# A change to a kernel

A Trainium2 kernel in raw Bass. Each change is traced through the code before it is run; then its result is given, and at the end why.

## The inputs

The reference program's inputs, by name, type and shape:

~~~text
L0_attn_x: float32 [16, 512, 256]
L0_attn_ln1_g: float32 [256]
L0_attn_ln1_b: float32 [256]
L0_attn_ln2_g: float32 [256]
L0_attn_ln2_b: float32 [256]
L0_attn_W_qkv: float32 [256, 768]
L0_attn_W_O: float32 [256, 256]
L0_attn_b_O: float32 [256]
L0_attn_W_ug: float32 [256, 384]
L0_attn_b_ug: float32 [384]
L0_attn_B_w: float32 [256, 128]
L0_attn_A: float32 [128]
L0_attn_C_w: float32 [128, 256]
L0_attn_mlp_W1: float32 [256, 1024]
L0_attn_mlp_b1: float32 [1024]
L0_attn_mlp_W2: float32 [1024, 256]
L0_attn_mlp_b2: float32 [256]
L0_ffn_gate_w: float32 [256, 8]
L0_ffn_dense_1_w: float32 [8, 1024, 256]
L0_ffn_dense_1_b: float32 [8, 1024]
L0_ffn_dense_2_w: float32 [8, 256, 512]
L0_ffn_dense_2_b: float32 [8, 256]
L0_c: float32 [16, 256]
L0_wmod: float32 [256, 1536]
~~~

## The kernel

This version passes the check below. Parts that the changes do not touch are left out, as marked.

~~~python
import math
from contextlib import ExitStack
import concourse.bass as bass
from concourse import mybir
ALU = mybir.AluOpType
ACT = mybir.ActivationFunctionType
AX = mybir.AxisListType
F32 = mybir.dt.float32
F16 = mybir.dt.float16
BF16 = mybir.dt.bfloat16
I32 = mybir.dt.int32
U32 = mybir.dt.uint32
P = 128
D = 256
KD = D // P
L = 512
TT = L // P
# ... lines 18 to 25 left out
E = 8
F = 512
FC = F // P
# ... lines 29 to 35 stand in the diff
BLANK = 3 * ROWS
class Counter:
    def __init__(self, sem, per):
        self.sem, self.per = sem, per
    def at(self, i, n):
        return max(i * self.per + n, 0) if isinstance(i, int) else i * self.per + n
# ... lines 42 to 44 left out
    def sb(self, name, shape, dt=F32):
        return self.ctx.enter_context(self.nc.sbuf_tensor(self.phase + name, shape, dt))
    def ps(self, name, shape, dt=F32):
        return self.ctx.enter_context(self.nc.psum_tensor(self.phase + name, shape, dt))
    def counter(self, name, per=1):
        return Counter(self.ctx.enter_context(self.nc.semaphore(self.phase + name)), per)
def wait_alone(eng, sem, value, passed):
    eng.wait_ge(sem, value).then_inc(passed.sem, 1)
def seed_inverse_root(dve, sig, i, n, var, v, y):
    dve.tensor_scalar(v, var, EPS, None, ALU.add).then_inc(sig.sem, 1)
    dve.wait_ge(sig.sem, sig.at(i, n + 1))
    dve.tensor_scalar(y.bitcast(I32), v.bitcast(I32), 1, None, ALU.logical_shift_right).then_inc(sig.sem, 1)
    dve.wait_ge(sig.sem, sig.at(i, n + 2))
    dve.tensor_scalar(y.bitcast(I32), y.bitcast(I32), -1.0, float(0x5F3759DF), ALU.mult, ALU.add
                      ).then_inc(sig.sem, 1)
def refine_inverse_root(pool, sig, i, n, v, y, a, passed):
    for _ in range(3):
        for op in (lambda: pool.tensor_tensor(a, y, y, ALU.mult),
                   lambda: pool.tensor_tensor(a, a, v, ALU.mult),
                   lambda: pool.tensor_scalar(a, a, -0.5, 1.5, ALU.mult, ALU.add),
                   lambda: pool.tensor_tensor(y, y, a, ALU.mult)):
            op().then_inc(sig.sem, 1)
            n += 1
            wait_alone(pool, sig.sem, sig.at(i, n), passed)
def inverse_root(dve, sig, i, var, v, y, a):
    n = 0
    steps = [lambda: dve.tensor_scalar(v, var, EPS, None, ALU.add),
             lambda: dve.tensor_scalar(y.bitcast(I32), v.bitcast(I32), 1, None, ALU.logical_shift_right),
             lambda: dve.tensor_scalar(y.bitcast(I32), y.bitcast(I32), -1.0, float(0x5F3759DF), ALU.mult, ALU.add),
             lambda: dve.tensor_scalar(v, v, -0.5, None, ALU.mult)]
    for _ in range(3):
        steps += [lambda: dve.tensor_tensor(a, y, y, ALU.mult),
                  lambda: dve.tensor_tensor(a, a, v, ALU.mult),
                  lambda: dve.scalar_tensor_tensor(out=y, in0=a, scalar=1.5, in1=y, op0=ALU.add, op1=ALU.mult)]
    for step in steps:
        step().then_inc(sig.sem, 1)
        n += 1
        dve.wait_ge(sig.sem, sig.at(i, n))
# ... lines 83 to 86 left out
class Startup:
    def __init__(self, nc, ctx, din, w, scratch, out, n_rows, banks):
        self.din, self.w, self.scratch, self.out, self.n_rows, self.pm = din, w, scratch, out, n_rows, banks
        self.NB = din["cT"].shape[2]
# ... lines 91 to 100 left out
        self.cT = m.sb("cT", [P, KD, self.NB])
        self.th = m.sb("th", [P, KD, self.NB])
        self.sc = m.sb("sc", [P, KD, self.NB])
        self.mod = m.sb("mod", [self.NB, 6 * D])
# ... lines 105 to 110 left out
        self.parts = m.sb("parts", [1, 3, 3, D], BF16)
# ... lines 112 to 126 stand in the diff
        self.made = m.counter("made")
# ... lines 128 to 136 left out
    def load_modulation(self, act):
        act.dma_start(self.cT[:], self.din["cT"]).then_inc(self.c_in.sem, 16)
        src = self.din["wmod"].rearrange("(k p) n -> p k n", p=P)
# ... lines 140 to 142 left out
    def load_job(self, sp, j):
        _, src, plus = self.jobs[j]
# ... lines 145 to 147 left out
    def load_vectors(self, sp):
        w, din = self.w, self.din
        for dst, src in ((w["g1"], din["ln1_g"]), (w["b1"], din["ln1_b"]), (w["bu"], din["b_u"]), (w["A"], din["A"]),
                         (w["g2"], din["ln2_g"]), (w["b2"], din["ln2_b"]), (w["mb1"], din["mlp_b1"])):
# ... lines 152 to 156 left out
        sp.dma_start(self.scratch["mod"][:, 0:2 * D], self.mod[:, 0:2 * D]).then_inc(self.mod_out.sem, 16)
    def store_rest(self, sp):
        sp.wait_ge(self.mod_sb.sem, 13)
        sp.dma_start(self.scratch["mod"][:, 2 * D:], self.mod[:, 2 * D:]).then_inc(self.mod_out.sem, 16)
# ... lines 161 to 169 left out
    def store_blanks(self, sp):
        sp.wait_ge(self.blanked.sem, 3)
        queue, out, xs = self.scratch["queue"], self.out, self.scratch["xs"]
        sp.dma_start(queue.rearrange("(p n) d -> p n d", n=BLANK), self.blank[0:queue.shape[0] // BLANK, :, :]
                     ).then_inc(self.blank_out.sem, 16)
        for dst, width in ((xs, 2 * D), (out, D)):
            sp.dma_start(dst[self.n_rows:self.n_rows + ROWS, :].rearrange("(r p) d -> p r d", p=P),
# ... lines 177 to 183 stand in the diff
            act.wait_ge(self.summed.sem, 1)
# ... lines 185 to 187 left out
    def low_part(self, eng, j, done):
        dst = self.jobs[j][0]
# ... lines 190 to 196 stand in the diff
                last = pe.matmul(self.pm[n][0:self.NB, :], self.sc[:, k, :], self.wmod[:, k, n * 512:(n + 1) * 512],
# ... lines 198 to 208 stand in the diff
    def raise_scale(self, dve, half, done):
        scale_ = self.mod[:, (3 * half + 1) * D:(3 * half + 2) * D]
        dve.wait_ge(self.mod_sb.sem, done)
        dve.tensor_scalar(scale_, scale_, 1.0, None, ALU.add).then_inc(self.mod_sb.sem, 1)
    def floor_gate(self, dve, half, done):
        gate_ = self.mod[:, (3 * half + 2) * D:(3 * half + 3) * D]
        dve.wait_ge(self.mod_sb.sem, done)
        dve.tensor_scalar(self.sgn[:], gate_, 0.0, 2.0, ALU.is_ge, ALU.mult).then_inc(self.mod_sb.sem, 1)
        dve.tensor_scalar(self.neg[:], gate_, -1.0, None, ALU.mult).then_inc(self.mod_sb.sem, 1)
        dve.wait_ge(self.mod_sb.sem, done + 2)
# ... lines 219 to 230 left out
    def add_drive(self, dve):
        src = self.stage[2]
# ... lines 233 to 251 left out
    def constants(self, pool):
        n = 0
        def step(ins):
            nonlocal n
            n += 1
            ins.then_inc(self.filled.sem, 1)
            pool.wait_ge(self.filled.sem, n)
        step(pool.memset(self.w["identf"][:], 1.0))
        step(pool.affine_select(out=self.w["identf"][:], in_=self.w["identf"][:], compare_op=ALU.is_equal, fill=0.0,
                                base=0, pattern=[[-1, P]], channel_multiplier=1))
# ... lines 262 to 288 left out
        step(pool.affine_select(out=self.w["pick"][:], in_=self.w["pick"][:], compare_op=ALU.is_equal, fill=0.0,
                                base=0, pattern=[[-1, 4], [0, P]], channel_multiplier=1))
        step(pool.memset(self.w["before"][:], 1.0))
        step(pool.affine_select(out=self.w["before"][:], in_=self.w["before"][:], compare_op=ALU.is_gt, fill=0.0,
                                base=0, pattern=[[1, P]], channel_multiplier=-1))
# ... lines 294 to 302 left out
        pool.sem_inc(self.made.sem, 1)
    def blanks(self, pool):
        pool.memset(self.zeros[:], 0.0).then_inc(self.blanked.sem, 1)
        pool.memset(self.blank[:], 0.0).then_inc(self.blanked.sem, 1)
# ... lines 307 to 325 stand in the diff
        xTh, xTl, V, mx = (w[n] for n in ("xTh", "xTl", "V", "mx"))
        Kt = m.sb("Kt", [P, 2, 2, L], F16)
        Kz = w["Kz"]
        drv = m.sb("drv", [P, L])
        st = m.sb("st", [P, L])
        sth = m.sb("sth", [P, L], F16)
        stl = m.sb("stl", [P, L], F16)
        prob = m.sb("prob", [P, 2, PAIRS * P])
        rden = m.sb("rden", [P, 2, KD, WIN])
        on = m.sb("on", [P, 2, KD, WIN])
# ... lines 336 to 342 stand in the diff
        pm = m.ps("pm", [P, 512])
        maxT = pm[:, 0:P // 2].bitcast(BF16)
        x_bank = k_bank = [sc[:, 0, :], sc[:, 1, :]]
        q_bank = [pj[:, 0, :], pj[:, 1, :]]
        drive_bank = sc[:, 2, :]
        v_bank = [sc[:, 3, :], pj[:, 0, :], pj[:, 1, :], pv[:]]
        gate_bank = [pj[:, 0, :], pj[:, 1, :]]
# ... lines 350 to 359 stand in the diff
        h_kept = m.counter("h_kept", 16)
        xT_mm = m.counter("xT_mm", 2)
# ... lines 362 to 391 left out
        gate_sb = m.counter("gate_sb", 2)
# ... lines 393 to 402 stand in the diff
        steps = range(NW + 3)
# ... lines 404 to 412 left out
        def _(sp):
# ... lines 414 to 416 left out
            def load_tile(b, t):
                sp.dma_start(x[:, t, :], din["x"][bass.ds(b, 1), t * P:(t + 1) * P, :].rearrange(
                    "a p d -> (a p) d")).then_inc(x_in.sem, 16)
# ... lines 420 to 425 stand in the diff
            def body(b, more):
                sp.wait_ge(k_lo.sem, k_lo.at(b, 2))
                for j in range(4):
                    r = slice(32 * j, 32 * j + 32)
# ... lines 430 to 432 left out
                sp.wait_ge(x1_sb.sem, x1_sb.at(b, 0))
# ... lines 434 to 440 left out
                for n, (part, t) in enumerate((("gate", 0), ("gate", 1), ("x", 0), ("gate", 2), ("x", 1), ("gate", 3),
# ... lines 442 to 446 left out
                    if part == "gate":
                        sp.dma_start(scratch["xs"][bass.ds(b * L + t * P, P), D:2 * D], gate
# ... lines 449 to 454 stand in the diff
                sp.dma_start(scratch["x1"][bass.ds(b, 1), :, :].rearrange("a (t p) d -> p (a t) d", p=P),
                             x1[:]).then_inc(x1_out.sem, 16)
# ... lines 457 to 468 left out
            body(0, True)
# ... lines 470 to 477 stand in the diff
        @block.tensor
        def _(pe):
            def transpose_x(b):
                pe.wait_ge(s_norm1.sem, s_norm1.at(b, 4))
                pe.wait_ge(maxed.sem, maxed.at(b, 0))
                for k in range(KD):
# ... lines 484 to 486 left out
                    last.then_inc(xT_mm.sem, 1)
# ... lines 488 to 655 left out
        def _(act):
            def affine(b):
                for k in range(KD):
                    act.wait_ge(xT_mm.sem, xT_mm.at(b, k + 1))
                    if k == 0:
                        act.wait_ge(xT_lo.sem, xT_lo.at(b, 0))
                    act.activation(xTf[:, k, :], x_bank[k], ACT.Identity, bias=w["b1"][:, k:k + 1],
                                   scale=w["g1"][:, k:k + 1]).then_inc(xT_f.sem, 1)
# ... lines 664 to 669 stand in the diff
                    act.copy(Kt[:, 0, c, :], k_bank[c]).then_inc(k_hi.sem, 1)
            def open_gates(b, u):
                act.wait_ge(gate_mm.sem, gate_mm.at(b, u + 1))
                if u == 0:
                    act.wait_ge(x1_sb.sem, x1_sb.at(b, 0))
                act.activation(mix[:, 2 * u:2 * u + 2, :].rearrange("p t d -> p (t d)"), gate_bank[u],
                               ACT.Tanh, scale=0.5).then_inc(gate_sb.sem, 1)
            def body(b, last):
# ... lines 678 to 691 left out
                for s in steps:
                    if 0 <= s - 1 < NW:
                        n = s - 1
                        act.wait_ge(k_scores.sem, k_scores.at(b, n + 1))
                        act.activation(prob[:, n % 2, :].rearrange("p (c j) -> p c j", c=2), sc[:, 2:4, :],
                                       ACT.Exp, scale=SCALE).then_inc(exped.sem, 1)
# ... lines 698 to 702 left out
                    if 0 <= s - 3 < NW:
# ... lines 704 to 709 stand in the diff
# ... lines 710 to 720 left out
# ... lines 721 to 735 stand in the diff
        def layer_norms(dve, b, part):
# ... lines 737 to 741 left out
            if part == 2:
                dve.wait_ge(xT_mm.sem, xT_mm.at(b, 0))
# ... lines 744 to 754 left out
        def _(dve):
# ... lines 756 to 760 left out
            def mix_tokens(b, t):
# ... lines 762 to 764 left out
                dve.scalar_tensor_tensor(out=mix[:, t, :], in0=mix[:, t, :], scalar=1.0, in1=out_bank[t][:, 0:D],
                                         op0=ALU.add, op1=ALU.mult).then_inc(gated.sem, 1)
# ... lines 767 to 770 left out
            def low_keys(b):
                for c in range(2):
                    dve.wait_ge(k_hi.sem, k_hi.at(b, c + 1))
# ... lines 774 to 779 stand in the diff
                for c in range(2):
                    dve.wait_ge(q_hi.sem, q_hi.at(b, 2 * c + 2))
                    for par in range(2):
                        dve.scalar_tensor_tensor(out=Ql[:, c, :, par, :], in0=by_window(q_bank[c]),
                                                 scalar=w["parity"][:, par:par + 1], in1=Qh[:, c, :, par, :],
                                                 op0=ALU.mult, op1=ALU.subtract).then_inc(q_lo.sem, 1)
                if not last:
                    layer_norms(dve, b + 1, 2)
                for s in steps:
# ... lines 789 to 799 left out
                    if 0 <= s - 3 < NW:
# ... lines 801 to 804 left out
                        if n > 1:
# ... lines 806 to 814 stand in the diff
                    if s == 0:
                        dve.wait_ge(drive_sb.sem, drive_sb.at(b, 1))
                        dve.wait_ge(st_lo.sem, st_lo.at(b, 0))
                        dve.tensor_tensor_scan(st[:], w["A"][:, 0:1].to_broadcast([P, L]), drv[:], 0.0, ALU.mult,
                                               ALU.add).then_inc(scanned.sem, 1)
# ... lines 820 to 825 left out
# ... lines 826 to 840 stand in the diff
                                      ALU.mult).then_inc(done.sem, 1)
# ... lines 842 to 845 left out
            dve.wait_ge(s_seed.sem, SEED)
# ... lines 847 to 854 left out
            for n, (i, op) in enumerate(((1, ALU.mult), (0, ALU.add))):
                src = nrm if i == 1 else h
# ... lines 857 to 861 left out
            dve.wait_ge(s_seed.sem, 2 * SEED)
# ... lines 863 to 871 left out
# ... lines 872 to 879 stand in the diff
                pool.tensor_tensor(h[:], nrm[:], shsc[:, 1:2, :].to_broadcast([P, TT, D]), ALU.mult
                                   ).then_inc(s_h.sem, 1)
                pool.wait_ge(s_h.sem, s_h.at(b, 1))
                pool.tensor_tensor(h[:], h[:], shsc[:, 0:1, :].to_broadcast([P, TT, D]), ALU.add
                                   ).then_inc(s_h.sem, 1)
            def body(b, last):
                if not last:
                    inverse_deviation(b + 1, 0)
# ... lines 888 to 905 stand in the diff
            start.constants(pool)
# ... lines 907 to 915 stand in the diff
HB = 4
POOLED = (0, 1, 2, 3)
def mlp(nc, din, w, x_w, scratch, out, NB, keep, capacity):
# ... lines 919 to 933 stand in the diff
        hd = [m.sb(n, [P, FMC, L], F16) for n in ("hidh", "hidl")]
        stage = m.sb("stage", [P, PIECE])
        piece = expert_pieces(din, x_w, stage)
        x2 = m.sb("x2", [P, TT, D])
        h2 = m.sb("h2", [P, TT, D])
# ... lines 939 to 957 left out
# ... lines 958 to 970 stand in the diff
# ... lines 971 to 980 left out
        s_h2 = m.counter("s_h2", TT)
# ... lines 982 to 1004 left out
        def half(ap, t):
            return ap[:, t % 2, 0:D]
        def rows_of(ap, b):
            return ap[bass.ds(b, 1), :, :].rearrange("a (t p) d -> p (a t) d", p=P)
        def token_rows(ap, b, lo, hi):
# ... lines 1010 to 1021 stand in the diff
                sp.wait_ge(x2_sb.sem, x2_sb.at(b, 0))
                sp.dma_start(xb[:], rows_of(scratch["x1"], b)).then_inc(xb_in.sem, 16)
                sp.dma_start(x[:], rows_of(din["x"], b)).then_inc(xb_in.sem, 16)
                sp.dma_start(ga[:], scratch["mod"][bass.ds(b, 1), 2 * D:3 * D].rearrange("a (i d) -> a i d", i=1)
                             .to_broadcast([P, 1, D])).then_inc(xb_in.sem, 16)
# ... lines 1027 to 1040 stand in the diff
                                            w["identf"][:])
                    last.then_inc(xT_mm.sem, 1)
# ... lines 1043 to 1111 left out
        def _(act):
# ... lines 1113 to 1117 left out
            def x_parts(b):
                for k in range(KD):
                    act.wait_ge(xT_mm.sem, xT_mm.at(b, k + 1))
                    act.activation(xTf[:, k, :], pj[:, k, :], ACT.Identity, bias=w["b2"][:, k:k + 1],
                                   scale=w["g2"][:, k:k + 1]).then_inc(xT_f.sem, 1)
# ... lines 1123 to 1168 left out
            act.wait_ge(x2_out.sem, 16 * NB)
# ... lines 1170 to 1214 stand in the diff
                dve.wait_ge(row_out.sem, row_out.at(a, 0))
                dve.wait_ge(hT_mm.sem, hT_mm.at(a, 0))
                dve.tensor_copy(rows[:, :, 0, :], h2[:]).then_inc(row_hi.sem, 1)
                dve.wait_ge(row_hi.sem, row_hi.at(a, 1))
                dve.tensor_tensor(rows[:, :, 1, :], h2[:], rows[:, :, 0, :], ALU.subtract).then_inc(row_lo.sem, 1)
            def choose(a):
                n = 0
                def step(ins, wait=True):
                    nonlocal n
                    ins.then_inc(route.sem, 1)
                    n += 1
                    if wait:
                        wait_alone(dve, route.sem, route.at(a, n), dve_passed)
# ... lines 1228 to 1240 left out
            def place(a):
# ... lines 1242 to 1261 left out
                for k, sign in ((0, 0.5), (1, -0.5)):
                    dve.tensor_scalar(entry[:, :, k, 1], gap[:], sign, 0.5, ALU.mult, ALU.add).then_inc(route.sem, 1)
                dve.wait_ge(counted.sem, counted.at(a, 1))
                dve.tensor_scalar(ids[:], ids[:], float(L), None, ALU.add).then_inc(counted.sem, 1)
# ... lines 1266 to 1271 left out
            def add_x1(b, t):
                if t == 0:
                    dve.wait_ge(xb_in.sem, xb_in.at(b, 48))
# ... lines 1275 to 1290 stand in the diff
                        dve.tensor_tensor(hd[1][:, c, :], hid[:, c % HB, :], hd[0][:, c, :], ALU.subtract
                                          ).then_inc(hid_lo.sem, 1)
                if behind >= 1:
# ... lines 1294 to 1303 left out
                if behind >= 2:
                    choose(b - 2)
                add_x1(b, 3)
                for n, (_, area, places) in enumerate(piece(b)):
# ... lines 1308 to 1321 stand in the diff
            for a in (NB - 2, NB - 1):
# ... lines 1323 to 1325 left out
        def _(pool):
            def send(a):
                wait_alone(pool, counted.sem, counted.at(a, 1), pool_passed)
                wait_alone(pool, route.sem, route.at(a, 20), pool_passed)
# ... lines 1330 to 1362 left out
def plan(nc, keep, capacity, n_tiles):
    with ExitStack() as ctx:
# ... lines 1365 to 1368 left out
        tile, ex, before, first = (row(n, n_tiles) for n in ("tile", "ex", "before", "first"))
# ... lines 1370 to 1404 left out
                lambda: dve.tensor_copy(keep["tiles"][:, 0, :], ex[:]),
                lambda: dve.tensor_copy(keep["tiles"][:, 1, :], first[:]),
# ... lines 1407 to 1410 left out
    half = FC // 2
# ... lines 1412 to 1451 left out
def experts(nc, w, x, keep, scratch, out, capacity, n_tiles):
# ... lines 1453 to 1458 left out
    with ExitStack() as ctx:
# ... lines 1460 to 1472 left out
        py = m.ps("py", [P, 2, 512])
# ... lines 1474 to 1483 left out
        passed = m.counter("passed")
# ... lines 1485 to 1499 left out
            return eng.value_load(keep["tiles"][0:1, 0, bass.ds(tile, 1)], min_val=0, max_val=E - 1)
        def row_of(eng, tile):
            return eng.value_load(keep["tiles"][0:1, 1, bass.ds(tile, 1)], min_val=0, max_val=last_row)
# ... lines 1503 to 1596 left out
        def _(dve):
            def body(tile, i, s):
# ... lines 1599 to 1608 left out
                def low(q):
# ... lines 1610 to 1670 left out
def program(nc, din, out, scratch, NB):
    capacity = NB * L + ROWS
    with ExitStack() as ctx:
        m = Memory(nc, ctx, "w_")
        w = {}
        keep = {"base": m.sb("base", [P, E]), "tiles": m.sb("tiles", [1, 2, n_tiles(NB)], I32)}
        def const(name, shape, dt=F32):
# ... lines 1678 to 1683 left out
        with ExitStack() as dense:
# ... lines 1685 to 1687 left out
            const("before", [P, P], BF16)
# ... lines 1689 to 1694 stand in the diff
                m = Memory(nc, mixer_only, "w_")
# ... lines 1696 to 1710 left out
                for name in ("xTh", "xTl"):
                    const(name, [P, KD, WIN + L], F16)
# ... lines 1713 to 1719 stand in the diff
                 "b1": m.sb("b1", [P, E, 2 * FC]), "b2": m.sb("b2", [P, E, D])}
            mlp(nc, din, w, x, scratch, out, NB, keep, capacity)
            plan(nc, keep, capacity, n_tiles(NB))
            expert_weights(nc, din, x, NB)
# ... lines 1724 to 1728 left out
    NB = a["x"].shape[0]
# ... lines 1730 to 1746 left out
def build(nc, arrays):
    NB = arrays["x"].shape[0]
    capacity = NB * L + ROWS
    din = {n: nc.dram_tensor(f"in_{n}", v.shape, mybir.dt.from_np(v.dtype), kind="ExternalInput").ap()
           for n, v in arrays.items()}
    out = nc.dram_tensor("out", (NB * L + ROWS, D), F32, kind="ExternalOutput").ap()
# ... lines 1753 to 1759 stand in the diff
# ... lines 1760 to 1764 left out
    NB = arrays["x"].shape[0]
# ... lines 1766 to 1768 left out
~~~

## The check

Each version is built for the chip and then run in the instruction-level simulator with its race detector on. The run must end, and the outputs must be finite and agree with the reference within bounds. A version can fail by a data race, a semaphore race, a deadlock, NaN or inf, wrong values, a read of memory that it has not written, or a refusal by the build. The simulator fills memory that was never written with NaN and refuses most reads of bytes that still belong to an earlier tile.

## Change 1, to the kernel above

~~~diff
--- before.py
+++ after.py
@@ -29,7 +29,7 @@
 EPS = 1e-5
 MASKED = -1e30
 SCALE = DH ** -0.5
-SEED, NEWTON = 3, 12
+SEED, NEWTON, SHIFT = 3, 12, 2
 ROOT = 13
 PIECE = 2 * F + FC // 2 * D
 ROWS = 256
@@ -112,15 +112,13 @@
         self.c_in = m.counter("c_in")
         self.b_in = m.counter("b_in")
         self.v_in = m.counter("v_in")
-        self.tanh_c = m.counter("tanh_c")
-        self.silu_c = m.counter("silu_c")
+        self.c_made = m.counter("c_made")
         self.mod_mm = m.counter("mod_mm")
         self.mod_sb = m.counter("mod_sb")
         self.mod_out = m.counter("mod_out")
         self.summed = m.counter("summed")
         self.high = m.counter("high")
         self.low = m.counter("low")
-        self.low_late = m.counter("low_late")
         self.grouped = m.counter("grouped")
         self.shaped = m.counter("shaped")
         self.filled = m.counter("filled")
@@ -177,7 +175,7 @@
                          self.zeros[:, :, 0:width]).then_inc(self.blank_out.sem, 16)
     def tanh(self, act):
         act.wait_ge(self.c_in.sem, 16)
-        act.activation(self.th[:], self.cT[:], ACT.Tanh, scale=0.5).then_inc(self.tanh_c.sem, 1)
+        act.activation(self.th[:], self.cT[:], ACT.Tanh, scale=0.5).then_inc(self.c_made.sem, 1)
     def high_part(self, act, j):
         dst, _, plus = self.jobs[j]
         if plus is not None:
@@ -190,7 +188,7 @@
         eng.wait_ge(self.high.sem, j + 1)
         eng.tensor_tensor(dst[1][:], self.stage[j][:], dst[0][:], ALU.subtract).then_inc(done.sem, 1)
     def modulation(self, pe):
-        pe.wait_ge(self.silu_c.sem, 2)
+        pe.wait_ge(self.c_made.sem, 3)
         for n in range(3):
             pe.wait_ge(self.mod_in[n].sem, 16)
             for k in range(KD):
@@ -198,11 +196,11 @@
                                  start=(k == 0), stop=(k == KD - 1))
             last.then_inc(self.mod_mm.sem, 1)
     def silu(self, dve):
-        dve.wait_ge(self.tanh_c.sem, 1)
+        dve.wait_ge(self.c_made.sem, 1)
         dve.scalar_tensor_tensor(out=self.sc[:], in0=self.th[:], scalar=1.0, in1=self.cT[:], op0=ALU.add,
-                                 op1=ALU.mult).then_inc(self.silu_c.sem, 1)
-        dve.wait_ge(self.silu_c.sem, 1)
-        dve.tensor_scalar(self.sc[:], self.sc[:], 0.5, None, ALU.mult).then_inc(self.silu_c.sem, 1)
+                                 op1=ALU.mult).then_inc(self.c_made.sem, 1)
+        dve.wait_ge(self.c_made.sem, 2)
+        dve.tensor_scalar(self.sc[:], self.sc[:], 0.5, None, ALU.mult).then_inc(self.c_made.sem, 1)
     def copy_modulation(self, dve, n):
         dve.wait_ge(self.mod_mm.sem, n + 1)
         dve.tensor_copy(self.mod[:, n * 512:(n + 1) * 512], self.pm[n][0:self.NB, :]).then_inc(self.mod_sb.sem, 1)
@@ -307,19 +305,20 @@
         pool.wait_ge(self.blanked.sem, 2)
         pool.iota(self.blank[:, :, 0:1].bitcast(I32), pattern=[[0, BLANK // ROWS], [1, ROWS]], base=self.n_rows,
                   channel_multiplier=0).then_inc(self.blanked.sem, 1)
-def mixer(nc, din, w, scratch, out, NB):
+def mixer(nc, din, w, keep, scratch, out, NB):
     with ExitStack() as ctx:
         m = Memory(nc, ctx, "mixer_")
         x = m.sb("x", [P, TT, D])
         shsc = m.sb("shsc", [P, 2, D])
-        nrm = m.sb("nrm", [P, TT, D])
+        nrm, x1 = keep["nrm"], keep["x1"]
         h = m.sb("h", [P, TT, D])
         hres = m.sb("hres", [P, TT, D])
-        stats = m.sb("stats", [P, TT, 6])
-        mv = m.sb("mv", [P, TT, 2])
-        ve = m.sb("ve", [P, TT])
-        rs = m.sb("rs", [P, TT])
-        nt = m.sb("nt", [P, TT])
+        stats = m.sb("stats", [P, 2 * TT, 6])
+        mv = m.sb("mv", [P, 2 * TT, 2])
+        ve = m.sb("ve", [P, 2 * TT])
+        rs = m.sb("rs", [P, 2 * TT])
+        nt = m.sb("nt", [P, 2 * TT])
+        off = m.sb("off", [P, TT])
         xTf = m.sb("xTf", [P, KD, L])
         Qh = m.sb("Qh", [P, 2, NW, 2, WIN], F16)
         Ql = m.sb("Ql", [P, 2, NW, 2, WIN], F16)
@@ -336,7 +335,6 @@
         oTh = m.sb("oTh", [P, 2, L], F16)
         oTl = m.sb("oTl", [P, 2, L], F16)
         mix = m.sb("mix", [P, TT, D])
-        x1 = m.sb("x1", [P, TT, D])
         sc = m.ps("sc", [P, 4, 512])
         pj = m.ps("pj", [P, 2, 512])
         pv = m.ps("pv", [P, 512])
@@ -350,10 +348,12 @@
         out_bank = [pm[:], sc[:, 2, :], sc[:, 3, :], pv[:]]
         x_in = m.counter("x_in", 16 * TT + 16)
         dve_passed, pool_passed = m.counter("dve_passed"), m.counter("pool_passed")
-        s_stats = m.counter("s_stats", 8)
-        s_aggr = m.counter("s_aggr", 8)
+        s_moments = m.counter("s_moments", 16)
+        x1_moments = m.counter("x1_moments", 8)
+        n1_sb = m.counter("n1_sb", TT)
+        n1_out, x1_out, n1_in = keep["n1_out"], keep["x1_out"], keep["n1_in"]
         s_seed = m.counter("s_seed", 2 * SEED)
-        s_rstd = m.counter("s_rstd", 2 * NEWTON)
+        s_rstd = m.counter("s_rstd", 2 * NEWTON + SHIFT)
         s_norm0 = m.counter("s_norm0", 4)
         s_h = m.counter("s_h", 2)
         s_norm1 = m.counter("s_norm1", 4)
@@ -393,10 +393,8 @@
         gated = m.counter("gated", TT)
         mixed = m.counter("mixed", TT)
         x1_sb = m.counter("x1_sb", TT)
-        x1_out = m.counter("x1_out", 16)
         gate_out = m.counter("gate_out", 16 * TT)
         h_first = m.counter("h_first")
-        root_first = m.counter("root_first")
         start = Startup(nc, ctx, din, w, scratch, out, NB * L, [pm[:], pv[:], sc[:, 3, :]])
         block = ctx.enter_context(nc.Block(no_gpsimd_drain=True))
         pvT = [bank[:, 0:2 * KD * WIN].rearrange("p (v g q) -> p v g q", v=2, g=KD) for bank in (pv, pj[:, 1, :])]
@@ -420,6 +418,9 @@
             def load_x(b):
                 for t in range(TT):
                     load_tile(b, t)
+            def store_n1(b, t):
+                sp.dma_start(scratch["n1"][bass.ds(b, 1), t * P:(t + 2) * P, :].rearrange("a (t p) d -> p (a t) d", p=P),
+                             x1[:, t:t + 2, :]).then_inc(n1_out.sem, 16)
             def load_modulation(b):
                 row = scratch["mod"][bass.ds(b, 1), 0:2 * D].rearrange("a (i d) -> a i d", i=2)
                 sp.dma_start(shsc[:], row.to_broadcast([P, 2, D])).then_inc(x_in.sem, 16)
@@ -449,6 +450,9 @@
                                      ).then_inc(gate_out.sem, 16)
                     elif more:
                         load_tile(b + 2, t)
+                    if n > 5 and not (isinstance(b, int) and b == 0):
+                        sp.wait_ge(n1_sb.sem, n1_sb.at(b - 1, 2 * n - 10))
+                        store_n1(b - 1, 2 * n - 12)
                 if more:
                     load_modulation(b + 2)
                 sp.wait_ge(x1_sb.sem, x1_sb.at(b, TT))
@@ -470,8 +474,10 @@
             with sp.Fori(1, NB - 2) as b:
                 body(b, True)
             body(NB - 2, False)
+            sp.wait_ge(xT_mm.sem, 2 * NB)
+            sp.wait_ge(n1_out.sem, n1_out.at(NB - 2, 0))
+            sp.dma_start(nrm[:], scratch["n1"][0, :, :].rearrange("(t p) d -> p t d", p=P)).then_inc(n1_in.sem, 16)
             body(NB - 1, False)
-            sp.wait_ge(x1_out.sem, 16 * NB)
             sp.wait_ge(start.blank_out.sem, 48)
             sp.wait_ge(start.v_in.sem, 16 * 7)
             sp.wait_ge(gate_out.sem, 16 * TT * NB)
@@ -664,6 +670,13 @@
                 for k in range(KD):
                     act.wait_ge(xT_f.sem, xT_f.at(b, k + 1))
                     act.copy(xTh[:, k, WIN:], xTf[:, k, :]).then_inc(xT_hi.sem, 1)
+            def normalize_x1(b, tiles):
+                done = (NB, NEWTON) if isinstance(b, int) and b == NB - 2 else (b + 2, 2 * NEWTON)
+                act.wait_ge(s_rstd.sem, s_rstd.at(done[0], done[1] + SHIFT))
+                act.wait_ge(x1_out.sem, x1_out.at(b + 1, 0))
+                for t in tiles:
+                    act.activation(x1[:, t, :], x1[:, t, :], ACT.Identity, bias=off[:, t:t + 1],
+                                   scale=rs[:, TT + t:TT + t + 1]).then_inc(n1_sb.sem, 1)
             def high_keys(b):
                 for c in range(2):
                     act.wait_ge(k_mm.sem, k_mm.at(b, c + 1))
@@ -704,6 +717,8 @@
                         n = s - 3
                         act.wait_ge(o_norm.sem, o_norm.at(b, n + 1))
                         act.copy(oTh[:, :, WIN * n:WIN * n + WIN], on[:, n % 2, :, :]).then_inc(oT_hi.sem, 1)
+                    if s in (6, 7) and not (isinstance(b, int) and b == 0):
+                        normalize_x1(b - 1, (2 * s - 12, 2 * s - 11))
                     if s == NW + 1 and not last:
                         affine(b + 1)
                 if not last:
@@ -721,15 +736,30 @@
             loop(act, body)
         def moments(dve, b, src, tiles):
             for t in tiles:
-                dve.bn_stats(stats[:, t, :], src[:, t, :]).then_inc(s_stats.sem, 1)
+                dve.bn_stats(stats[:, t, :], src[:, t, :]).then_inc(s_moments.sem, 1)
+        def columns_of(b, half):
+            return slice(TT if isinstance(b, int) and b == NB else 0,
+                         2 * TT if half == 1 and not (isinstance(b, int) and b < 2) else TT)
         def aggregate(dve, b, half):
-            wait_alone(dve, s_stats.sem, s_stats.at(b, 4 * half + 4), dve_passed)
+            if not (isinstance(b, int) and b == NB):
+                wait_alone(dve, s_moments.sem, s_moments.at(b, 8 * half + 4), dve_passed)
+                for t in range(TT):
+                    dve.bn_aggr(mv[:, t, :], stats[:, t, :]).then_inc(s_moments.sem, 1)
+                dve.wait_ge(s_moments.sem, s_moments.at(b, 8 * half + 8))
+            cols = columns_of(b, half)
+            if cols.stop > TT:
+                dve.wait_ge(x1_moments.sem, x1_moments.at(b - 1, 0))
+            seed_inverse_root(dve, s_seed, b, 0 if isinstance(b, int) and b == NB else SEED * half, mv[:, cols, 1], ve[:, cols], rs[:, cols])
+        def x1_stats(dve, b):
+            dve.wait_ge(x1_sb.sem, x1_sb.at(b + 1, 0))
             for t in range(TT):
-                dve.bn_aggr(mv[:, t, :], stats[:, t, :]).then_inc(s_aggr.sem, 1)
-            dve.wait_ge(s_aggr.sem, s_aggr.at(b, 4 * half + 4))
-            seed_inverse_root(dve, s_seed, b, SEED * half, mv[:, :, 1], ve[:], rs[:])
+                dve.bn_stats(stats[:, TT + t, :], x1[:, t, :]).then_inc(x1_moments.sem, 1)
+        def x1_mean(dve, b):
+            dve.wait_ge(x1_moments.sem, x1_moments.at(b, 4))
+            for t in range(TT):
+                dve.bn_aggr(mv[:, TT + t, :], stats[:, TT + t, :]).then_inc(x1_moments.sem, 1)
         def normalize(dve, b, src, half, done):
-            dve.wait_ge(s_rstd.sem, s_rstd.at(b, NEWTON * (half + 1)))
+            dve.wait_ge(s_rstd.sem, s_rstd.at(b, NEWTON + half * (NEWTON + SHIFT)))
             for t in range(TT):
                 dve.tensor_scalar(nrm[:, t, :], src[:, t, :], mv[:, t, 0:1], rs[:, t:t + 1], ALU.subtract,
                                   ALU.mult).then_inc(done.sem, 1)
@@ -774,6 +804,7 @@
                     dve.tensor_tensor(Kt[:, 1, c, :], k_bank[c], Kt[:, 0, c, :], ALU.subtract
                                       ).then_inc(k_lo.sem, 1)
             def body(b, last):
+                first = isinstance(b, int) and b == 0
                 if not last:
                     layer_norms(dve, b + 1, 0)
                     layer_norms(dve, b + 1, 1)
@@ -806,9 +837,16 @@
                             dve.wait_ge(oT_lo.sem, oT_lo.at(b, n - 1))
                         dve.tensor_tensor(on[:, n % 2, :, :], pvT[n % 2][:, 0, :, :], rden[:, n % 2, :, :],
                                           ALU.mult).then_inc(o_norm.sem, 1)
+                    if not first:
+                        if s == 1:
+                            x1_stats(dve, b - 1)
+                        if s == 2:
+                            x1_mean(dve, b - 1)
                     if not last:
                         for part in NORMS.get(s, ()):
                             layer_norms(dve, b + 1, part)
+                    elif s == 3:
+                        aggregate(dve, NB, 1)
                     if s < NW:
                         dve.wait_ge(maxT_mm.sem, maxT_mm.at(b, s + 1))
                         dve.tensor_copy(w["shift"][:, s % 2, :], maxT).then_inc(maxT_sb.sem, 1)
@@ -826,15 +864,16 @@
                 if not last:
                     low_keys(b + 1)
             def refine(half):
-                n = 10 * half
+                n = NEWTON * half
                 for step in [lambda: dve.tensor_scalar(ve[:], ve[:], -0.5, None, ALU.mult)] + 3 * [
                         lambda: dve.tensor_tensor(nt[:], rs[:], rs[:], ALU.mult),
                         lambda: dve.tensor_tensor(nt[:], nt[:], ve[:], ALU.mult),
                         lambda: dve.scalar_tensor_tensor(out=rs[:], in0=nt[:], scalar=1.5, in1=rs[:], op0=ALU.add,
                                                          op1=ALU.mult)]:
-                    step().then_inc(root_first.sem, 1)
+                    step().then_inc(s_rstd.sem, 1)
                     n += 1
-                    dve.wait_ge(root_first.sem, n)
+                    dve.wait_ge(s_rstd.sem, n)
+                dve.sem_inc(s_rstd.sem, NEWTON + (SHIFT if half else 0) - 10)
             def normalize_first(src, done):
                 for t in range(TT):
                     dve.tensor_scalar(nrm[:, t, :], src[:, t, :], mv[:, t, 0:1], rs[:, t:t + 1], ALU.subtract,
@@ -872,8 +911,17 @@
         @block.gpsimd
         def _(pool):
             def inverse_deviation(b, half):
-                pool.wait_ge(s_seed.sem, s_seed.at(b, SEED * (half + 1)))
-                refine_inverse_root(pool, s_rstd, b, NEWTON * half, ve[:], rs[:], nt[:], pool_passed)
+                done = 0 if isinstance(b, int) and b == NB else half
+                pool.wait_ge(s_seed.sem, s_seed.at(b, SEED * (done + 1)))
+                cols = columns_of(b, half)
+                refine_inverse_root(pool, s_rstd, b, NEWTON * done, ve[:, cols], rs[:, cols], nt[:, cols], pool_passed)
+                if cols.stop > TT:
+                    n = NEWTON * (done + 1)
+                    pool.tensor_tensor(off[:], mv[:, TT:, 0], rs[:, TT:], ALU.mult).then_inc(s_rstd.sem, 1)
+                    wait_alone(pool, s_rstd.sem, s_rstd.at(b, n + 1), pool_passed)
+                    pool.tensor_scalar(off[:], off[:], -1.0, None, ALU.mult).then_inc(s_rstd.sem, 1)
+                elif half == 1:
+                    pool.sem_inc(s_rstd.sem, SHIFT)
             def modulate(b):
                 pool.wait_ge(s_norm0.sem, s_norm0.at(b, 4))
                 pool.wait_ge(h_kept.sem, h_kept.at(b, 0))
@@ -888,18 +936,17 @@
                     modulate(b + 1)
                 pool.wait_ge(st_hi.sem, st_hi.at(b, 1))
                 pool.tensor_tensor(stl[:], st[:], sth[:], ALU.subtract).then_inc(st_lo.sem, 1)
-                if not last:
-                    inverse_deviation(b + 1, 1)
-                else:
+                inverse_deviation(NB if last else b + 1, 1)
+                if last:
                     for j in range(6, 9):
-                        start.low_part(pool, j, start.low_late)
+                        start.low_part(pool, j, start.low)
                 for n in range(NW):
                     tok = slice(WIN * n, WIN * n + WIN)
                     pool.wait_ge(oT_hi.sem, oT_hi.at(b, n + 1))
                     pool.tensor_tensor(oTl[:, :, tok], on[:, n % 2, :, :], oTh[:, :, tok], ALU.subtract
                                        ).then_inc(oT_lo.sem, 1)
                 pool.wait_ge(h_kept.sem, h_kept.at(b, 16))
-                pool.wait_ge(x1_out.sem, x1_out.at(b, 0))
+                pool.wait_ge(n1_out.sem, n1_out.at(b, 0))
                 for t in range(TT):
                     pool.wait_ge(mixed.sem, mixed.at(b, t + 1))
                     pool.tensor_tensor(x1[:, t, :], mix[:, t, :], hres[:, t, :], ALU.add).then_inc(x1_sb.sem, 1)
@@ -907,9 +954,8 @@
             start.split_rows(pool)
             start.blanks(pool)
             pool.wait_ge(h_first.sem, 8)
-            pool.wait_ge(root_first.sem, 20)
+            pool.wait_ge(s_rstd.sem, 2 * NEWTON + SHIFT)
             pool.sem_inc(s_h.sem, 2)
-            pool.sem_inc(s_rstd.sem, 2 * NEWTON)
             loop(pool, body)
 ROUTE = 20
 GATE_TOP = 9.0 / (1.0 + math.exp(-1.702 * 9.0))
@@ -919,15 +965,14 @@
     assert NB <= 2 * E
     with ExitStack() as ctx:
         m = Memory(nc, ctx, "mlp_")
-        xa = m.sb("xa", [P, TT, D])
         xb = m.sb("xb", [P, TT, D])
         x = m.sb("x", [P, TT, D])
         ga = m.sb("ga", [P, 1, D])
         shsc = m.sb("shsc", [P, 2, D])
-        nrm = m.sb("nrm", [P, TT, D])
-        stats = m.sb("stats", [P, 2, TT, 6])
-        mv = m.sb("mv", [P, 2, TT, 2])
-        ve, rs, nt = (m.sb(n, [P, 2, TT]) for n in ("ve", "rs", "nt"))
+        nrm, x1 = keep["nrm"], keep["x1"]
+        stats = m.sb("stats", [P, TT, 6])
+        mv = m.sb("mv", [P, TT, 2])
+        ve, rs, nt = (m.sb(n, [P, TT]) for n in ("ve", "rs", "nt"))
         xTf = m.sb("xTf", [P, KD, L])
         xT = [m.sb(n, [P, KD, L], F16) for n in ("xTh", "xTl")]
         hid = m.sb("hid", [P, HB, L])
@@ -958,13 +1003,12 @@
         pg = m.ps("pg", [P, 512])
         pp = m.ps("pp", [P, 512])
         base = keep["base"]
-        xa_in = m.counter("xa_in", 16)
+        n1_in, n1_out, x1_out = keep["n1_in"], keep["n1_out"], keep["x1_out"]
         xb_in = m.counter("xb_in", 48)
         sh_in = m.counter("sh_in", 16)
         dve_passed, pool_passed = m.counter("dve_passed"), m.counter("pool_passed")
-        s_stats, s_aggr = m.counter("s_stats", 4), m.counter("s_aggr", 4)
         root = m.counter("root", ROOT)
-        s_norm = m.counter("s_norm", 4)
+        last_norm = m.counter("last_norm")
         t_stats, t_aggr = m.counter("t_stats", 4), m.counter("t_aggr", 4)
         t_norm = m.counter("t_norm", 4)
         xT_mm, xT_f = m.counter("xT_mm", 2), m.counter("xT_f", 2)
@@ -1010,12 +1054,14 @@
             return ap[bass.ds(b * L, L), lo:hi].rearrange("(t p) d -> p t d", p=P)
         @block.sync
         def _(sp):
-            def load_x1(b):
-                sp.dma_start(xa[:], rows_of(scratch["x1"], b)).then_inc(xa_in.sem, 16)
             def body(b, behind, last):
+                if behind == 1:
+                    sp.wait_ge(last_norm.sem, TT)
+                    sp.dma_start(rows_of(scratch["n1"], NB - 1), x1[:]).then_inc(n1_out.sem, 32)
+                    sp.wait_ge(n1_out.sem, n1_out.at(NB, 0))
                 if not last:
-                    sp.wait_ge(s_norm.sem, s_norm.at(b + 1, 0))
-                    load_x1(b + 1)
+                    sp.wait_ge(xT_mm.sem, xT_mm.at(b, 2))
+                    sp.dma_start(nrm[:], rows_of(scratch["n1"], b + 1)).then_inc(n1_in.sem, 16)
                 sp.wait_ge(piece_lo.sem, piece_lo.at(b, 0))
                 for src, area, _ in piece(b):
                     sp.dma_start(area, src).then_inc(piece_in.sem, 16)
@@ -1027,14 +1073,14 @@
                 sp.wait_ge(s_h2.sem, s_h2.at(b, 0))
                 sp.dma_start(shsc[:], scratch["mod"][bass.ds(b, 1), 3 * D:5 * D]
                              .rearrange("a (i d) -> a i d", i=2).to_broadcast([P, 2, D])).then_inc(sh_in.sem, 16)
-            load_x1(0)
+            sp.wait_ge(x1_out.sem, 16 * NB)
             loop(sp, body)
         @block.tensor
         def _(pe):
             def transpose_x(b):
                 for k in range(KD):
                     if k == 0:
-                        pe.wait_ge(s_norm.sem, s_norm.at(b, 4))
+                        pe.wait_ge(n1_in.sem, n1_in.at(b + 1, 0))
                         pe.wait_ge(hid_f.sem, hid_f.at(b, 0))
                     for t in range(TT):
                         last = pe.transpose(pj[:, k, t * P:(t + 1) * P], nrm[:, t, k * P:(k + 1) * P],
@@ -1170,45 +1216,34 @@
             act.wait_ge(row_out.sem, 16 * NB)
         @block.vector
         def _(dve):
-            def moments_x1(b):
-                dve.wait_ge(xa_in.sem, xa_in.at(b, 16))
+            def last_x1():
+                dve.wait_ge(x1_out.sem, 16 * NB)
                 for t in range(TT):
-                    dve.bn_stats(stats[:, 0, t, :], xa[:, t, :]).then_inc(s_stats.sem, 1)
+                    dve.bn_stats(stats[:, t, :], x1[:, t, :]).then_inc(t_stats.sem, 1)
+                deviations(0)
+                for t in range(TT):
+                    dve.tensor_scalar(x1[:, t, :], x1[:, t, :], mv[:, t, 0:1], rs[:, t:t + 1], ALU.subtract,
+                                      ALU.mult).then_inc(last_norm.sem, 1)
             def moments_x2(a):
                 for t in range(TT):
                     dve.wait_ge(x2_sb.sem, x2_sb.at(a, t + 1))
-                    dve.bn_stats(stats[:, 1, t, :], x2[:, t, :]).then_inc(t_stats.sem, 1)
-            def deviations(passed, of_x1, of_x2):
-                if of_x1 is not None:
-                    dve.wait_ge(s_norm.sem, s_norm.at(of_x1, 0))
-                    wait_alone(dve, s_stats.sem, s_stats.at(of_x1, 4), dve_passed)
-                    for t in range(TT):
-                        dve.bn_aggr(mv[:, 0, t, :], stats[:, 0, t, :]).then_inc(s_aggr.sem, 1)
-                if of_x2 is not None:
-                    dve.wait_ge(s_h2.sem, s_h2.at(of_x2, 0))
-                    wait_alone(dve, t_stats.sem, t_stats.at(of_x2, 4), dve_passed)
-                    for t in range(TT):
-                        dve.bn_aggr(mv[:, 1, t, :], stats[:, 1, t, :]).then_inc(t_aggr.sem, 1)
-                    dve.wait_ge(t_aggr.sem, t_aggr.at(of_x2, 4))
-                if of_x1 is not None:
-                    dve.wait_ge(s_aggr.sem, s_aggr.at(of_x1, 4))
-                k = slice(0 if of_x1 is not None else 1, 2 if of_x2 is not None else 1)
-                inverse_root(dve, root, passed, mv[:, k, :, 1], ve[:, k, :], rs[:, k, :], nt[:, k, :])
-            def norm_x1(b):
-                dve.wait_ge(xT_mm.sem, xT_mm.at(b, 0))
+                    dve.bn_stats(stats[:, t, :], x2[:, t, :]).then_inc(t_stats.sem, 1)
+            def deviations(passed):
+                wait_alone(dve, t_stats.sem, t_stats.at(passed, 4), dve_passed)
                 for t in range(TT):
-                    dve.tensor_scalar(nrm[:, t, :], xa[:, t, :], mv[:, 0, t, 0:1], rs[:, 0, t:t + 1], ALU.subtract,
-                                      ALU.mult).then_inc(s_norm.sem, 1)
+                    dve.bn_aggr(mv[:, t, :], stats[:, t, :]).then_inc(t_aggr.sem, 1)
+                dve.wait_ge(t_aggr.sem, t_aggr.at(passed, 4))
+                inverse_root(dve, root, passed, mv[:, :, 1], ve[:], rs[:], nt[:])
             def scale_x2(a):
                 dve.wait_ge(sh_in.sem, sh_in.at(a, 16))
                 dve.wait_ge(row_lo.sem, row_lo.at(a, 0))
                 for t in range(TT):
-                    dve.scalar_tensor_tensor(out=h2[:, t, :], in0=x2[:, t, :], scalar=mv[:, 1, t, 0:1],
+                    dve.scalar_tensor_tensor(out=h2[:, t, :], in0=x2[:, t, :], scalar=mv[:, t, 0:1],
                                              in1=shsc[:, 1, :], op0=ALU.subtract, op1=ALU.mult).then_inc(t_norm.sem, 1)
             def shift_x2(a):
                 for t in range(TT):
                     dve.wait_ge(t_norm.sem, t_norm.at(a, t + 1))
-                    dve.scalar_tensor_tensor(out=h2[:, t, :], in0=h2[:, t, :], scalar=rs[:, 1, t:t + 1],
+                    dve.scalar_tensor_tensor(out=h2[:, t, :], in0=h2[:, t, :], scalar=rs[:, t:t + 1],
                                              in1=shsc[:, 0, :], op0=ALU.mult, op1=ALU.add).then_inc(s_h2.sem, 1)
             def split_rows(a):
                 dve.wait_ge(s_h2.sem, s_h2.at(a, TT))
@@ -1275,16 +1310,14 @@
                 dve.wait_ge(out_mm.sem, out_mm.at(b, t + 1))
                 dve.tensor_tensor(xb[:, t, :], half(po, t), xb[:, t, :], ALU.add).then_inc(out_sb.sem, 1)
             def body(b, behind, last):
-                if not last:
-                    moments_x1(b + 1)
+                if behind == 0:
+                    last_x1()
                 if behind >= 3:
                     place(b - 3)
                 if behind >= 1:
                     moments_x2(b - 1)
-                if behind >= 1 or not last:
-                    deviations(b + 1, None if last else b + 1, b - 1 if behind >= 1 else None)
-                if not last:
-                    norm_x1(b + 1)
+                    dve.wait_ge(s_h2.sem, s_h2.at(b - 1, 0))
+                    deviations(b)
                 for c in range(FMC):
                     if c not in POOLED:
                         dve.wait_ge(hid_hi.sem, hid_hi.at(b, c + 1))
@@ -1308,14 +1341,12 @@
                     dve.wait_ge(piece_hi.sem, piece_hi.at(b, n + 1))
                     dve.tensor_tensor(places[1], area, places[0], ALU.subtract).then_inc(piece_lo.sem, 1)
             dve.wait_ge(ready.sem, 3)
-            moments_x1(0)
-            deviations(0, 0, None)
-            norm_x1(0)
             low_x(0)
             loop(dve, body)
             place(NB - 3)
             moments_x2(NB - 1)
-            deviations(NB + 1, None, NB - 1)
+            dve.wait_ge(s_h2.sem, s_h2.at(NB - 1, 0))
+            deviations(NB)
             scale_x2(NB - 1)
             shift_x2(NB - 1)
             split_rows(NB - 1)
@@ -1689,6 +1720,9 @@
             const("b23", [P, D], BF16)
             for name, k in (("g1", KD), ("b1", KD), ("g2", KD), ("b2", KD), ("mb1", FMC), ("bu", 1), ("A", 1)):
                 const(name, [P, k])
+            for name in ("nrm", "x1"):
+                keep[name] = m.sb(name, [P, TT, D])
+            keep.update(n1_in=m.counter("n1_in", 16), n1_out=m.counter("n1_out", 32), x1_out=m.counter("x1_out", 16))
             halves("w1", KD, FM)
             halves("w2", FMC, D)
             with ExitStack() as mixer_only:
@@ -1713,7 +1747,7 @@
                 const("Kz", [P, 2, 2, 2, WIN + L], F16)
                 const("V", [P, NW, PAIRS, 2, 2 * DH])
                 const("halfone", [P, 2, 2 * DH])
-                mixer(nc, din, w, scratch, out, NB)
+                mixer(nc, din, w, keep, scratch, out, NB)
             m = Memory(nc, dense, "x_")
             x = {"w1": [m.sb(f"w1{i}", [P, 2 * E, 2 * F], F16) for i in range(2)],
                  "w2": [m.sb(f"w2{i}", [P, 2 * E, FC // 2, D], F16) for i in range(2)],
@@ -1753,7 +1787,7 @@
     queue_rows = E * capacity + ROWS
     queue_rows += -queue_rows % BLANK
     scratch = {}
-    for name, shape, dt in (("mod", (NB, 6 * D), F32), ("x1", (NB, L, D), F32),
+    for name, shape, dt in (("mod", (NB, 6 * D), F32), ("x1", (NB, L, D), F32), ("n1", (NB, L, D), F32),
                             ("xs", (NB * L + ROWS, 2 * D), F32), ("queue", (queue_rows, 2), F32)):
         scratch[name] = nc.dram_tensor(f"scratch_{name}", shape, dt).ap()
     program(nc, din, out, scratch, NB)
~~~

### Trace

1. The hunks, in order.
- Constants: `SHIFT = 2`.
- Startup: `tanh_c` and `silu_c` become `c_made`; `low_late` becomes `low`.
- Mixer buffers: `nrm` and `x1` come from `keep`. `stats`, `mv`, `ve`, `rs`, `nt` grow from TT to 2*TT columns. `off` is new.
- Mixer counters: `s_moments` (16), `x1_moments` (8), `n1_sb` (4), `s_rstd` now 26 per batch, kept `n1_out`, `x1_out`, `n1_in`. `root_first` is gone.
- Sync: `store_n1`, and a preload of `nrm`.
- ScalarE: `normalize_x1` at s = 6, 7.
- VectorE: `aggregate` over `columns_of`, `x1_stats`, `x1_mean`, and `refine` counting on `s_rstd`.
- GpSimd: `inverse_deviation` over columns, `off`, and a wait on `n1_out`.
- mlp: the x1 norm is removed except for the last batch (`last_x1`); `nrm` is loaded from `scratch["n1"]`.
- program and build: the kept tensors, three counters, and DRAM `n1`.

2. `c_made`: tanh makes it 1. `silu` waits 1, adds 1, waits 2, adds 1. The tensor engine waits 3. Each increment is ordered after the previous one, so the values are unambiguous. For `low`, the late increments of jobs 6 to 8 join the earlier ones; the waits on `low` are in left-out lines, so nothing is concluded there.

3. `s_moments`: a batch gives 4 stats, 4 aggr, 4 stats, 4 aggr, which is 16. `aggregate` waits `8 * half + 4` and `8 * half + 8`, i.e. 4, 8, 12, 16. These match provided half 1's stats follow half 0's aggregation, which they must, because `h` is made from the half-0 norm.

4. `s_rstd`, batch 0: `refine(0)` makes 10 increments, then `sem_inc` 12 + 0 - 10 = 2, giving 12. `refine(1)` starts at n = 12, reaches 22, and `sem_inc` 4 gives 26. GpSimd waits `2 * NEWTON + SHIFT` = 26 before its own increments.
- Batch 1: 12, then 12 and `sem_inc` 2, total 52.
- Batch 2 on: 12, then 12, then two for `off`, again 26.
- Index NB: `done` = 0, 12 increments and two for `off`, so 26*NB + 14, which is what `normalize_x1(NB - 2)` awaits.
The counts close.

5. x1 moments: in body 1 `x1_stats(0)` waits `x1_sb` 4 and adds 4; `x1_mean(0)` waits 4 and adds 4. `aggregate(2, 1)` waits `x1_moments.at(1, 0)` = 8. In body NB-1 the wait at s == 3 is 8*(NB-1), met after s == 2. Where `NORMS` places half 1 is left out. `s_seed` at NB starts from 6*NB, with n = 0, also consistent.

6. Can `x1` be overwritten too early? `normalize_x1(b - 1)` waits `x1_out.at(b, 0)` = 16b, so the raw store has read `x1`. It also waits `s_rstd`, which follows the stats through the seed. The sync engine waits `n1_sb` at 4(b-1)+2 and +4 and stores tiles 0-1 and 2-3, adding 32. GpSimd's next write of `x1` waits `n1_out.at(b, 0)` = 32b, the full count of every store issued, so the Trainium skill's DMA page warning about partial counts does not bite. The next writes of `mv[:, TT:]`, `rs[:, TT:]` and `off` come after `x1_sb` of that write, hence after ScalarE's reads. This place closes.

7. `nrm` preload: it waits `xT_mm` 2*NB, all transposes, and `n1_out` 32(NB-2), which includes batch 0. The mixer's last body writes no more norms into `nrm`. In mlp the tensor engine waits `n1_in` 16(b+1), and the reload waits mlp's `xT_mm.at(b, 2)`. `n1[NB-2]` is ordered by GpSimd's wait 32(NB-1), then `x1_sb`, then the store that raises `x1_out`, for which mlp's sync engine waits 16*NB.

8. `last_x1`: it waits `x1_out` 16*NB, makes 4 `t_stats`, and `deviations(0)` takes index 0; `deviations(b)` then takes index b, and NB at the end. 13 root increments each match `ROOT`. The store adds 32 in one DMA. The Trainium skill's DMA page says an increment that is a larger multiple of 16 is completed by the sequencer; the wait is for 32*NB, the full total, so an early excess does no harm. The removed `s_norm` wait guarded `mv` before `bn_aggr`. In body 1 the x1 `tensor_scalar` reads precede the `bn_stats` awaited at `t_stats.at(1, 4)` on the same VectorE queue, which the Trainium skill calls strict FIFO, so the rewrite comes after them.

9. The widened buffers need every user checked for width. `ve`, `rs` and `nt` are now [P, 8]. GpSimd uses `ve[:, cols]`, `rs[:, cols]`, `nt[:, cols]`. The seed uses `mv[:, cols, 1], ve[:, cols], rs[:, cols]`. `refine` for batch 0 has unchanged operands: `dve.tensor_scalar(ve[:], ve[:], -0.5, None, ALU.mult)`, then `tensor_tensor(nt[:], rs[:], rs[:], ALU.mult)`. Those now name columns 0 to 7.

10. Who has written columns 4 to 7 of `ve` and `rs` by then? For b = 0, `columns_of(0, 0)` is `slice(0, TT)`. `columns_of(0, 1)` has `half == 1` but b is an int below 2, so it is also `slice(0, 4)`. The seed therefore writes only `ve[:, 0:4]` and `rs[:, 0:4]`. The first seed over all eight columns is `aggregate(2, 1)` in body 1, far later, since GpSimd does not enter its loop until `s_rstd` reaches 26. The start lines 847 to 871 are partly left out, but they are unchanged and were written for [P, 4] tensors; no printed line fills the other half.

11. Is `refine` really run? GpSimd's wait for `s_rstd` 26 at the start can be met only by its increments, as the old wait on `root_first` 20 was. So its first instruction, on VectorE, reads `ve[:, 4:8]`, bytes of a fresh mixer tensor that nothing has written. The simulator holds NaN there. The next reads `rs[:, 4:8]` likewise.

12. Would the NaN reach an output? Columns 4 to 7 are rewritten by the seed of `aggregate(2, 1)` before ScalarE reads them, and `normalize_first` uses only columns t < 4. The values would be correct if the read were tolerated. The check, however, fails this read of memory the version has not written.

13. Weighing: the counts, the `x1` reuse and the mlp hand-over close on the printed lines. The certain fault, met in batch 0's startup on every schedule, is `refine` reading the unwritten half of `ve` and `rs`. It is an uninitialised read first, and NaN on the way second. The forecast is a failure by a read of never-written memory.

Verdict before the run: it reads memory that it has not written, or goes out of bounds (chance of passing: 10 in 100).

### Result

The version read memory that it had not written, or went out of bounds.

~~~text
RuntimeError: Attempt to read data for sbuf tensor mixer_ve (id: 62) accessed memory that's partially uninitialized
~~~

## Trying a fix

Steps 10 and 11 found it: the message names `mixer_ve`, partially uninitialized because `aggregate` seeds four of its eight columns before `refine` reads `ve[:]`. A repair can limit every `refine` operand, `rs` and `nt` included, to the seeded `0:TT`.

~~~diff
--- before.py
+++ after.py
@@ -866,8 +866,9 @@
             def refine(half):
                 n = NEWTON * half
-                for step in [lambda: dve.tensor_scalar(ve[:], ve[:], -0.5, None, ALU.mult)] + 3 * [
-                        lambda: dve.tensor_tensor(nt[:], rs[:], rs[:], ALU.mult),
-                        lambda: dve.tensor_tensor(nt[:], nt[:], ve[:], ALU.mult),
-                        lambda: dve.scalar_tensor_tensor(out=rs[:], in0=nt[:], scalar=1.5, in1=rs[:], op0=ALU.add,
+                v, y, a = ve[:, 0:TT], rs[:, 0:TT], nt[:, 0:TT]
+                for step in [lambda: dve.tensor_scalar(v, v, -0.5, None, ALU.mult)] + 3 * [
+                        lambda: dve.tensor_tensor(a, y, y, ALU.mult),
+                        lambda: dve.tensor_tensor(a, a, v, ALU.mult),
+                        lambda: dve.scalar_tensor_tensor(out=y, in0=a, scalar=1.5, in1=y, op0=ALU.add,
                                                          op1=ALU.mult)]:
                     step().then_inc(s_rstd.sem, 1)
~~~

The first eight-column use is then `aggregate(2, 1)`, whose seed writes `ve` and `rs` from `mv` columns that `x1_mean` has filled, and GpSimd writes `nt` before reading it. Instruction counts stay 10 per `refine`, so `s_rstd` still reaches 26, and no space is added. The remaining risk is a later fault that the startup stop hid, such as an ordering of `n1_out`, `nrm` or `x1` that rests on left-out lines. A pass is the likelier outcome. Chance of passing: 77 in 100.

The patched version passed the check.

The pass confirms that `refine` over columns 0 to 3 removes the unwritten read, and that the stopped run hid no fault that this check finds; the patched version was not run on a chip. The patch cures the fault. It adds no wait, and gives up neither an overlap nor a part of the change. The printed code shows no other place to mend. The pass does not prove each counter right by itself.

## Why change 1 failed

The deciding rule comes from the message and the stated check: a VectorE read of unwritten SBUF bytes fails, whether or not its result is used. Before the change the tensors were exactly `[P, TT]`, so a whole-tensor operand covered only what the seed had written.

On a chip the extra columns would hold arbitrary numbers. `normalize_first` uses only columns 0 to 3, and the later seed overwrites 4 to 7 before `normalize_x1` reads `rs[:, TT + t:TT + t + 1]`. By the printed code only the checker objects; not run on a chip.

The trace in hindsight. Steps 9 to 11 decided it, and they hold: they set the widened tensors beside the whole-tensor operands of `refine`. Step 12's view that results would be right if the read were tolerated follows from the printed readers, but no run tested it.

Step 10 rested partly on left-out startup lines; the message confirms that they do not fill the whole of `ve`. The failing run may have stopped before the semaphore counts of steps 3 to 5 and the hand-overs of steps 6 to 8 came into play. The patched version leaves them as they were and passes, which agrees with those steps without proving each one alone.

To carry over. When a change widens a tensor, list each remaining whole-tensor operand such as `ve[:]`, above all in a separate first-batch path, and check that every added column is written before that read, or limit the operand to the columns that are written.
